# A change to a kernel

A Trainium2 kernel in raw Bass. Each change is traced through the code before it is run; then its result is given, and at the end why.

## The inputs

From the reference program:

~~~python
kernel_name = 'mk_adaln_ffn_d2_seqx_r4_3d198b'
~~~

The reference program's inputs, by name, type and shape:

~~~text
x: float32 [32, 64, 1024]
cond_128: float32 [32, 128]
fside_S_0: float32 [64]
L0_cond_W0: float32 [128, 128]
L0_cond_b0: float32 [128]
L0_cond_W1: float32 [128, 128]
L0_cond_b1: float32 [128]
L0_cond_W2: float32 [128, 8]
L0_cond_b2: float32 [8]
L0_cond_weight: float32 [8, 64, 64, 1]
L0_cond_bias_k: float32 [8, 64]
L0_ffn_weight: float32 [1024, 1024]
L0_ffn_bias: float32 [1024]
L0_ffn_gate_w: float32 [8, 1024]
L0_ffn_in_channel_scale: float32 [8, 1024]
L0_ffn_out_channel_scale: float32 [8, 1024]
L1_cond_weight: float32 [64, 16, 9]
L1_cond_c_weight: float32 [64, 128]
L1_ffn_W: float32 [1024, 1024]
L1_ffn_b: float32 [1024]
L1_ffn_Wq: float32 [256, 1024]
L1_ffn_Wk: float32 [256, 1024]
L1_ffn_A: float32 [8, 16, 1024]
L1_ffn_Bm: float32 [8, 1024, 16]
~~~

## The kernel

This version passes the check below. Parts that the changes do not touch are left out, as marked.

~~~python
from contextlib import ExitStack
import concourse.bass as bass
from concourse import mybir
F32 = mybir.dt.float32
F32R = mybir.dt.float32r
ALU = mybir.AluOpType
ACT = mybir.ActivationFunctionType
AX = mybir.AxisListType
P = 128
B, S, H = 32, 64, 1024
TILES = B * S // P
PAIRS = TILES // 2
L8 = H // P
HALF = 512
E = 8
K8 = 8
R = 16
DK = 32
GROUPS, CG, TAPS = 4, 16, 9
NBG = 2 * GROUPS
NB = P + 1
NQK = 2 * E * DK
NA = E * R
NH = (NQK + NA) // 2
NW = 2 * NH + HALF
EP = 32
C_W0, C_CT, C_B0, C_B1 = 0, 128, 160, 161
C_W1, C_W2, C_CW = 162, 290, 298
C_GATE, C_ID, C_SEL = 362, 618, 746
C_RLO, C_SLO, C_SSG = 754, 755, 756
C_END = 757
PRODUCTS = ((0, 0), (0, 1), (1, 0))
TURN_AT, BLOCK_AT, SUM_AT, CONV0_AT = 7, 18, 26, 8
SIGNS_FIRST = 4
LORA_AT = 11
R_B2, R_FS, R_BK = 0, 8, 72
R_HALF, R_TILE, R_END = 136, 264, 392
def adaln_ffn_kernel(nc, x, consts, rows, mix, wsign, scales, bias0, toep, wearly, wlate, bm, bias1, out):
    x1_dram = nc.dram_tensor("x1_scratch", (TILES * P, H), F32, kind="Internal").ap()
    rows_dram = nc.dram_tensor("token_rows_scratch", (2, B, S), F32, kind="Internal").ap()
    aggb_row = rows_dram[0:1].rearrange("a b s -> a (b s)")
    ctx_row = rows_dram[1:2].rearrange("a b s -> a (b s)")
    ctx = ExitStack()
    with ctx:
        def sb(name, shape, dt=F32):
            return ctx.enter_context(nc.sbuf_tensor(name, shape, dt))
        def sem(name):
            return ctx.enter_context(nc.semaphore(name))
        def sems(name):
            return [sem(f"{name}{p}") for p in range(2)]
        cst = sb("cst", [P, C_END])
        rws = sb("rws", [64, R_END])
        late = sb("late", [P, 2 * L8 * HALF], F32R)
        early = sb("early", [P, 2, L8, NW], F32R)
        lora = sb("lora", [P, 2, H], F32R)
        band = sb("band", [P, 2 * GROUPS, P])
        late_raw = sb("late_raw", [P, 2, H])
        stage = sb("stage", [P, 2, NW])
        scale_w = sb("scale_w", [P, HALF], F32R)
        parts = sb("parts", [P, 2, 2, L8, P], F32R)
        y_t = sb("y_t", [P, 2, L8, P])
        work = sb("work", [P, 3, H])
        xs = sb("xs", [P, 2, H])
        raw = sb("raw", [P, 2, NBG, NB])
        mix_w = sb("mix_w", [P, S, K8])
        weighted = sb("weighted", [P, S, K8])
        agg = sb("agg", [P, 2, S])
        att_bc = sb("att_bc", [P, TILES, K8])
        bias_bc = sb("bias_bc", [P, H])
        row_bc = sb("row_bc", [P, 2, P])
        routing = sb("routing", [P, P])
        routing_hi = sb("routing_hi", [P, P], F32R)
# ... lines 73 to 78 left out
        hid = sb("hid", [P, 2, B])
        att = sb("att", [B, 64])
        att_t = sb("att_t", [K8, B])
        tok_rows = sb("tok_rows", [B, 2, S])
        signs = late[:, :].rearrange("p (c n) -> p c n", c=L8)
        wlate_s = late[:, :].rearrange("p (a c n) -> p a c n", a=2, c=L8)
        z_t = y_t[:, 0, :, :]
        os_sb = work[:, 0, :]
        resid = work[:, 1:3, :]
        sign_src = [stage[:, 0, 0:H], stage[:, 1, 0:H], late_raw[:, 0, :], late_raw[:, 1, :], os_sb,
                    band[:, :, :].rearrange("p a n -> p (a n)"), resid[:, 0, :], resid[:, 1, :]]
        att_tiles = wh[0:B, :].rearrange("b (t k) -> b t k", t=TILES)
        att_rep = qk[0:K8, :, :].rearrange("k a n -> k (a n)").rearrange("k (b r) -> k b r", b=4)
        late_src = [late_raw[:, 0, :], late_raw[:, 1, :], stage[:, 1, 0:H], xs[:, 0, :]]
        ident = cst[:, C_ID:C_ID + P]
        bank = [ctx.enter_context(nc.psum_tensor(f"bank{k}", [P, HALF], F32)) for k in range(8)]
        consts_loaded = [sem(f"consts_loaded{k}") for k in range(3)]
        rows_loaded = sem("rows_loaded")
        mix_loaded = sem("mix_loaded")
        scales_loaded = sem("scales_loaded")
        bias0_loaded = sem("bias0_loaded")
        bias1_loaded = sem("bias1_loaded")
        x_loaded = sems("x_loaded")
        x_again_loaded = sems("x_again_loaded")
        aggb_loaded = sems("aggb_loaded")
        ctx_loaded = sems("ctx_loaded")
        stage_loaded = sems("stage_loaded")
        stage_hi = sems("stage_hi")
        stage_lo = sems("stage_lo")
# ... lines 108 to 110 left out
        ctx_done = sem("ctx_done")
        att_step = sem("att_step")
        att_exp = sem("att_exp")
        att_turned = sem("att_turned")
        att_t_ready = sem("att_t_ready")
        aggb_done = sem("aggb_done")
        tok_rows_ready = sem("tok_rows_ready")
        att_rep_ready = sem("att_rep_ready")
        att_tiled = sem("att_tiled")
        att_spread = sem("att_spread")
        att_bc_ready = sem("att_bc_ready")
        first_rows_done = sem("first_rows_done")
        first_rows_ready = sem("first_rows_ready")
        sign_loaded = [sem(f"sign_loaded{c}") for c in range(L8)]
        signs_ready = sem("signs_ready")
        agg_weighted = sem("agg_weighted")
        agg_ready = sem("agg_ready")
# ... lines 128 to 181 left out
        def tile_rows(dram, t):
            return dram[bass.ds(t * P, P), :]
        @block.sync
        def _(sp):
            def load_x(i, p):
                sp.dma_start(xs[:, p, :], tile_rows(x, 2 * i + p)).then_inc(x_loaded[p], 16)
            def load_row(row, i, p, loaded):
                src = row[0:1, bass.ds((2 * i + p) * P, P)]
                sp.dma_start(row_bc[:, p, :], src.broadcast_to([P, P])).then_inc(loaded[p], 16)
            def load_stage(p, src, n):
                sp.dma_start(stage[:, p, 0:n], src).then_inc(stage_loaded[p], 16)
            def load_consts(k, lo, hi):
                sp.dma_start(cst[:, lo:hi], consts[:, lo:hi]).then_inc(consts_loaded[k], 16)
            def load_sign(c):
                sp.dma_start(sign_src[c], wsign[:, c, :]).then_inc(sign_loaded[c], 16)
            load_consts(0, C_W0, C_W1)
            sp.dma_start(rws[:, :], rows).then_inc(rows_loaded, 16)
            load_consts(2, C_GATE, C_END)
            load_x(0, 0)
            for c in range(3):
                load_sign(c)
            sp.dma_start(bias_bc[:, 0:HALF], scales).then_inc(scales_loaded, 16)
            load_sign(3)
            load_x(0, 1)
            for c in range(4, L8):
                load_sign(c)
            sp.wait_ge(tok_rows_ready, 2)
            sp.dma_start(rows_dram.rearrange("a b s -> b a s"), tok_rows[:, :, :]).then_inc(rows_stored, 16)
            def load_next(i, p, biased):
                sp.wait_ge(y_biased, biased)
                load_x(i, p)
                load_row(aggb_row, i, p, aggb_loaded)
            def load_again(i, p):
                sp.dma_start(resid[:, p, :], tile_rows(x, 2 * i + p)).then_inc(x_again_loaded[p], 16)
            sp.wait_ge(rows_stored, 16)
            load_next(1, 0, 2)
            for p in range(2):
                sp.wait_ge(signs_ready, 7 + p)
                load_again(0, p)
            sp.wait_ge(scale_ready, 1)
            sp.dma_start(bias_bc[:, :], bias0.broadcast_to([P, H])).then_inc(bias0_loaded, 16)
            load_next(1, 1, 4)
            late_pairs = wlate.rearrange("q (k c) n -> k q (c n)", c=2)
# ... lines 225 to 230 left out
            def store_x1(i, p):
                sp.wait_ge(x1_ready, 4 * i + 2 * p + 2)
                sp.dma_start(tile_rows(x1_dram, 2 * i + p), resid[:, p, :]).then_inc(x1_stored[p], 16)
            def replace_x1(i, p):
                store_x1(i, p)
                sp.wait_ge(x1_stored[p], 16 * (i + 1))
                load_again(i + 1, p)
            def next_chunk(i):
                sp.wait_ge(stage_hi[0], i + 1)
                sp.wait_ge(stage_lo[0], i + 1)
                load_stage(0, wearly[:, bass.ds(i + 1, 1), :].rearrange("p a n -> p (a n)"), NW)
# ... lines 242 to 254 left out
            sp.dma_start(stage[:, 1, 0:H], late_pairs[2]).then_inc(late_loaded[2], 16)
            sp.wait_ge(y_done, 2 * TILES - 2)
            sp.dma_start(xs[:, 0, :], late_pairs[3]).then_inc(late_loaded[3], 16)
            for p in range(2):
# ... lines 259 to 262 left out
            def load_raw(i, p):
                sp.wait_ge(x1_stored[p], 16 * (i + 1))
                src = tile_rows(x1_dram, 2 * i + p).rearrange("(n c) (l q) -> l c n q", c=CG, l=L8)
                half = L8 // 2
                for lo in range(2):
                    for l in range(half):
                        part = (lo * half + l) * CG
                        at = 1 - lo
                        sp.dma_start(raw[part:part + CG, p, :, at:at + P],
                                     src[(1 - lo) * half + l]).then_inc(raw_loaded[p], 16)
# ... lines 273 to 275 left out
            replace_x1(last - 1, 1)
            sp.wait_ge(xb_ready, 2 * TILES)
            sp.dma_start(bias_bc[:, :], bias1.broadcast_to([P, H])).then_inc(bias1_loaded, 16)
            store_x1(last, 0)
            store_x1(last, 1)
            def load_resid(i, p):
                sp.dma_start(resid[:, p, :], tile_rows(x1_dram, 2 * i + p)).then_inc(resid_loaded[p], 16)
# ... lines 283 to 285 left out
            def store_out(i, p, both):
                sp.wait_ge(out_ready, both)
                sp.dma_start(tile_rows(out, 2 * i + p), resid[:, p, :]).then_inc(out_stored[p], 16)
# ... lines 289 to 295 left out
                    sp.wait_ge(out_stored[p], 16 * (i + 1))
                    load_resid(i + 1, p)
            store_out(last, 0, 4 * last + 2)
            for h in range(2):
                sp.wait_ge(out_ready, 4 * last + 3 + h)
                cols = slice(h * HALF, (h + 1) * HALF)
                sp.dma_start(tile_rows(out, TILES - 1)[:, cols], resid[:, 1, cols]).then_inc(out_stored[1], 16)
            for p in range(2):
                sp.wait_ge(out_stored[p], 16 * (PAIRS + p))
        @block.tensor
        def _(pe):
            mm = nc.tensor.matmul
            pe.wait_ge(consts_loaded[0], 16)
            mm(bank[0][:, 0:B], cst[:, C_W0:C_W0 + P], cst[:, C_CT:C_CT + B], start=True, stop=True).then_inc(mlp_done, 1)
            pe.wait_ge(consts_loaded[1], 16)
            pe.wait_ge(mlp_act, 1)
            mm(bank[0][:, B:2 * B], cst[:, C_W1:C_W1 + P], hid[:, 0, :], start=True, stop=True).then_inc(mlp_done, 1)
            pe.wait_ge(mlp_act, 2)
            mm(bank[2][0:B, 0:K8], hid[:, 1, :], cst[:, C_W2:C_W2 + K8], start=True, stop=True).then_inc(mlp_done, 1)
            mm(bank[7][0:B, 0:S], cst[:, C_CT:C_CT + B], cst[:, C_CW:C_CW + S], start=True, stop=True).then_inc(ctx_done, 1)
            pe.wait_ge(consts_loaded[2], 16)
            pe.wait_ge(att_tiled, 1)
            mm(bank[2][:, 0:P], rws[0:B, R_HALF:R_HALF + P], wh[0:B, :], start=True, stop=True).then_inc(att_spread, 1)
            nc.tensor.transpose(bank[3][0:K8, 0:B], att[:, 32:32 + K8], ident[0:B, 0:B]).then_inc(att_turned, 1)
            bias_k = rws[0:K8, R_BK:R_BK + S]
            pe.wait_ge(att_t_ready, 1)
            mm(bank[5][0:B, 0:S], att_t[:, :], bias_k, start=True, stop=True).then_inc(aggb_done, 1)
            pe.wait_ge(att_rep_ready, 1)
            for b in range(4):
                last = mm(bank[4][:, b * S:(b + 1) * S], att_rep[:, b, :], bias_k, start=True, stop=True)
            last.then_inc(first_rows_done, 1)
            def inputs_of_y(i, p):
                pe.wait_ge(x_loaded[p], 16 * (i + 1))
                pe.wait_ge(agg_ready, 2 * i + p + 1)
            def product_y(i, p):
                for c in range(L8):
                    for b in range(2):
                        for g in range(2):
                            at = c * P + g * S
                            rows = slice(b * S, (b + 1) * S)
                            made = mm(bank[b][g * S:(g + 1) * S, c * S:(c + 1) * S], xs[rows, p, at:at + S],
                                      agg[rows, p, :], start=True, stop=True)
                        if c == L8 - 1:
                            made.then_inc(y_done, 1)
            def product_logits(i, p, first_tile=False):
                pe.wait_ge(y_biased, 4 * i + 2 * p + 2)
                if not first_tile:
                    pe.wait_ge(gate_exp, 2 * i + p)
                for c in range(L8):
                    at = slice(EP * (c % 4), EP * (c % 4) + EP)
                    made = mm(bank[2][at, 0:P], cst[:, C_GATE + c * EP:C_GATE + (c + 1) * EP], y_t[:, p, c, :],
                              start=(c < 4), stop=(c >= 4))
                made.then_inc(logits_made, 1)
            def sum_logits(i, p, first_tile=False):
                pe.wait_ge(logits_copied, 2 * i + p + 1)
                if not first_tile:
                    pe.wait_ge(u_ready, 4 * i + 2 * p - 1)
                mm(bank[2][:, 0:E], logits_t[:, :], cst[:, C_SEL:C_SEL + E], start=True, stop=True).then_inc(logits_done, 1)
            def turn_routing(i, p, first_tile=False):
                pe.wait_ge(routing_ready, 2 * i + p + 1)
                if not first_tile:
                    pe.wait_ge(u_ready, 4 * i + 2 * p)
                nc.tensor.transpose(bank[3][:, 0:P], routing[:, :], ident).then_inc(routing_turned, 1)
            def product_scales(i, p, first_tile=False, copied=1):
                pe.wait_ge(routing_split, 2 * i + p + 1)
                pe.wait_ge(logits_copied, 2 * i + p + copied)
                if not first_tile:
                    pe.wait_ge(out_scale_ready, 4 * i + 2 * p)
                for c in range(4):
                    for h in range(2):
                        rows = slice(32 * h, 32 * h + 32)
                        made = mm(bank[2 + h][:, c * P:(c + 1) * P], scale_w[rows, c * P:(c + 1) * P],
                                  routing_t[rows, :], start=True, stop=True)
                        if c == 3:
                            made.then_inc(in_scale_done, 1)
                    if c < 2:
                        rows = slice(64 + 32 * c, 96 + 32 * c)
                        mm(bank[6 + c][:, :], routing_t[rows, :], scale_w[rows, :], start=True,
                           stop=True).then_inc(out_scale_done, 1)
            def ffn0_step(i, p, k, first_tile=False):
                h, c, a = k // 16, k % 16 // 8 * 4 + k % 4, k % 8 // 4
                if k in (0, 8):
                    pe.wait_ge(u_hi, 4 * i + 2 * p + 1 + k // 8)
                if k in (4, 12):
                    pe.wait_ge(u_lo, 4 * i + 2 * p + 1 + k // 8)
                if k % 16 == 0 and not first_tile:
                    pe.wait_ge(scaled, 4 * i + 2 * p - 1 + h)
                if first_tile and h == 0 and a == 0:
                    pe.wait_ge(signs_ready, c + 1)
                last = mm(bank[4 + h][:, :], parts[:, p, a, c, :], signs[:, c, h * HALF:(h + 1) * HALF],
                          start=(k % 16 == 0), stop=(k % 16 == 15))
                if k % 16 == 15:
                    last.then_inc(ffn0_done, 1)
            inputs_of_y(0, 0)
            product_y(0, 0)
            inputs_of_y(0, 1)
            product_logits(0, 0, True)
            product_y(0, 1)
            sum_logits(0, 0, True)
            turn_routing(0, 0, True)
            pe.wait_ge(scale_ready, 1)
            product_scales(0, 0, True)
            def period0(i, p, one, two=None, three=None):
                for k in range(32):
                    if k == TURN_AT:
                        turn_routing(*one)
                    if k == BLOCK_AT:
                        if three:
                            inputs_of_y(*three)
                        if two:
                            product_logits(*two)
                        if three:
                            product_y(*three)
                        product_scales(*one, copied=2 if two else 1)
                    if k == SUM_AT and two:
                        sum_logits(*two)
                    ffn0_step(i, p, k)
            for k in range(32):
                if k == 6:
                    pe.wait_ge(u_ready, 1)
                    product_logits(0, 1)
                if k == 10:
                    inputs_of_y(1, 0)
                    sum_logits(0, 1)
                    product_y(1, 0)
                if k == 16:
                    turn_routing(0, 1)
                if k == 22:
                    inputs_of_y(1, 1)
                    product_logits(1, 0)
                    product_y(1, 1)
                    product_scales(0, 1, copied=2)
                if k == 28:
                    sum_logits(1, 0)
                ffn0_step(0, 0, k, True)
            period0(0, 1, (1, 0), (1, 1), (2, 0))
            with pe.Fori(1, PAIRS - 2) as i:
# ... lines 433 to 438 left out
            def inputs_of_conv(i, p):
                pe.wait_ge(raw_loaded[p], (i + 1) * (16 * L8))
            def product_conv(p, other):
                low, high = slice(0, S), slice(S, P)
                steps = ((low, 1, slice(0, P)), (high, 0, slice(0, P)), (low, 0, low), (high, 1, high))
                for n in range(NBG):
                    for k, (rows, s, cols) in enumerate(steps):
                        into = (bank[n // 4], bank[other + n // 4])[k % 2]
                        at = (n % 4) * P
# ... lines 448 to 453 left out
            for k in range(32):
                if k == CONV0_AT:
                    pe.wait_ge(y_biased, 2 * TILES)
                    pe.wait_ge(band_loaded, 16)
                    pe.wait_ge(pads_zeroed, 2)
                    pe.wait_ge(u_ready, 2 * TILES)
                    inputs_of_conv(0, 0)
                    product_conv(0, 2)
                ffn0_step(last_i, 1, k)
            def z_step(dst, w, p, k, close=True):
                c, (a, b) = k // 3, PRODUCTS[k % 3]
                return mm(dst, parts[:, p, a, c, :], w(b, c), start=(k == 0), stop=(close and k == 23))
            def period1(i, p, ni, q, late_ready=None):
                pe.wait_ge(z_hi, 4 * i + 2 * p + 2)
                pe.wait_ge(z_lo, 4 * i + 2 * p + 2)
                for h in range(2):
                    for k in range(24):
                        if h == 1 and k == 12 and ni is not None:
                            inputs_of_conv(ni, q)
                            if late_ready:
                                pe.wait_ge(out_scale_ready, 2 * TILES)
                            else:
                                pe.wait_ge(out_ready, 4 * i + 2 * p)
# ... lines 477 to 480 left out
                if late_ready:
                    pe.wait_ge(scaled, 2 * TILES)
                o = [bank[4 + 2 * p], bank[5 + 2 * p]]
                for k in range(24):
# ... lines 485 to 490 left out
                def add_lora(h):
                    for k, (a, b) in enumerate(PRODUCTS):
                        last = mm(o[h][:, :], wh_t[:, a, :], lora[:, b, h * HALF:(h + 1) * HALF],
                                  start=False, stop=(k == 2))
                    last.then_inc(ffn1_done, 1)
# ... lines 496 to 506 left out
            pe.wait_ge(z_biased, 2)
            pe.wait_ge(u_ready, 2 * TILES)
            period1(0, 0, 0, 1, True)
            def gates(i, p):
                pe.wait_ge(qk_mult, 2 * i + p)
                pe.wait_ge(z_biased, 4 * i + 2 * p + 2)
# ... lines 513 to 516 left out
                    gates(i, p)
                    pe.wait_ge(out_ready, 4 * i + 2 * p - 2)
                    period1(i, p, i + p, 1 - p)
            gates(last_i, 0)
            pe.wait_ge(out_ready, 4 * last_i - 2)
            period1(last_i, 0, last_i, 1)
            gates(last_i, 1)
            pe.wait_ge(out_ready, 4 * last_i)
            period1(last_i, 1, None, None)
        @block.scalar
        def _(act):
            do = nc.scalar.activation
            act.dma_start(cst[:, C_W1:C_GATE], consts[:, C_W1:C_GATE]).then_inc(consts_loaded[1], 16)
            act.dma_start(mix_w[:, :, :], mix).then_inc(mix_loaded, 16)
            for k in range(2):
                act.wait_ge(mlp_done, k + 1)
                do(hid[:, k, :], bank[0][:, k * B:(k + 1) * B], ACT.Gelu,
                   bias=cst[:, C_B0 + k:C_B0 + k + 1]).then_inc(mlp_act, 1)
            act.wait_ge(att_step, 2)
            do(att[:, 16:16 + K8], att[:, 0:K8], ACT.Exp, bias=att[:, 8:9], accum_out=att[:, 9:10]).then_inc(att_exp, 1)
            act.wait_ge(att_turned, 1)
            do(att_t[:, :], bank[3][0:K8, 0:B], ACT.Copy).then_inc(att_t_ready, 1)
            do(att_rep[:, :, :], bank[3][0:K8, 0:4].rearrange("k (b a) -> k b a", a=1).broadcast_to([K8, 4, P]),
               ACT.Copy).then_inc(att_rep_ready, 1)
            act.wait_ge(first_rows_done, 1)
            do(row_bc[:, :, :].rearrange("p a n -> p (a n)"), bank[4][:, 0:2 * P], ACT.Copy).then_inc(first_rows_ready, 1)
            def take_signs(c):
                act.wait_ge(sign_loaded[c], 16)
                do(signs[:, c, :], sign_src[c], ACT.Sign).then_inc(signs_ready, 1)
            for c in range(SIGNS_FIRST - 1):
                take_signs(c)
            act.wait_ge(scales_loaded, 16)
            do(scale_w[:, :], bias_bc[:, 0:HALF], ACT.Copy, scale=cst[:, C_SSG:C_SSG + 1]).then_inc(scale_hi, 1)
            take_signs(SIGNS_FIRST - 1)
            def copy_logits(i, p):
                act.wait_ge(logits_made, 2 * i + p + 1)
                do(logits_t[:, :], bank[2][:, 0:P], ACT.Copy).then_inc(logits_copied, 1)
            def gate_exps(i, p):
                act.wait_ge(gate_max, 2 * i + p + 1)
                do(gate[:, 8:16], bank[2][:, 0:E], ACT.Exp, bias=gate[:, 0:1], accum_out=gate[:, 1:2]).then_inc(gate_exp, 1)
            def spread_routing(i, p):
                act.wait_ge(gate_rcp, 2 * i + p + 1)
                do(routing[:, :].rearrange("p (a e) -> p a e", e=E),
                   gate[:, 8:16].rearrange("p (a e) -> p a e", a=1).broadcast_to([P, P // E, E]), ACT.Copy,
                   scale=gate[:, 4:5]).then_inc(routing_ready, 1)
            def round_routing(i, p):
                act.wait_ge(routing_turned, 2 * i + p + 1)
                do(routing_hi[:, :], bank[3][:, 0:P], ACT.Copy).then_inc(routing_rounded, 1)
            def round_parts(i, p, src, ready, done, cols, halves=(0, 1)):
                for h in halves:
                    act.wait_ge(ready, 4 * i + 2 * p + h + 1)
                    do(cols(parts[:, p, 0], h), cols(src, h), ACT.Copy).then_inc(done, 1)
            by_block = lambda a, h: a[:, 4 * h:4 * h + 4, :]
            by_token = lambda a, h: a[:, :, 64 * h:64 * h + 64]
            def copy_out_scale(i, p, h, reused=True):
                act.wait_ge(out_scale_done, 4 * i + 2 * p + h + 1)
                if reused:
                    act.wait_ge(x1_ready, 4 * i + 2 * p - 1 + h)
                do(os_sb[:, h * HALF:(h + 1) * HALF], bank[6 + h][:, :], ACT.Copy).then_inc(out_scale_ready, 1)
            def round_stage(p, n, loaded, dst):
                act.wait_ge(stage_loaded[p], loaded)
                do(dst, stage[:, p, 0:n], ACT.Copy).then_inc(stage_hi[p], 1)
            def round_u(i, p, fresh=False):
                if not fresh:
                    act.wait_ge(ffn0_done, 4 * i + 2 * p - 2)
                round_parts(i, p, y_t[:, p], u_ready, u_hi, by_block)
            copy_logits(0, 0)
            take_signs(SIGNS_FIRST)
            gate_exps(0, 0)
            spread_routing(0, 0)
            take_signs(SIGNS_FIRST + 1)
            round_routing(0, 0)
            take_signs(SIGNS_FIRST + 2)
            act.wait_ge(signs_ready, SIGNS_FIRST + 3)
            round_u(0, 0, True)
            take_signs(SIGNS_FIRST + 3)
            copy_out_scale(0, 0, 0, False)
            copy_out_scale(0, 0, 1, False)
            copy_logits(0, 1)
            gate_exps(0, 1)
            spread_routing(0, 1)
            act.wait_ge(signs_ready, L8)
            round_routing(0, 1)
            copy_logits(1, 0)
            round_u(0, 1, True)
            gate_exps(1, 0)
            spread_routing(1, 0)
            copy_out_scale(0, 1, 0)
            round_stage(1, H, 16, lora[:, 0, :])
            def period0(i, p, one, two=None, chunk=None):
                if one:
                    round_routing(*one)
                copy_out_scale(i, p, 1)
                if chunk is not None:
                    round_stage(0, NW, (chunk + 1) * 16, early[:, 0, bass.ds(chunk, 1), :].rearrange("p a n -> p (a n)"))
                if two:
                    copy_logits(*two)
                if one:
                    round_u(*one)
                if two:
                    gate_exps(*two)
                    spread_routing(*two)
                if one:
                    copy_out_scale(*one, 0)
            period0(0, 1, (1, 0), (1, 1), 0)
            with act.Fori(1, PAIRS - 1) as i:
                period0(i, 0, (i, 1), (i + 1, 0))
                period0(i, 1, (i + 1, 0), (i + 1, 1), i)
            last = PAIRS - 1
            period0(last, 0, (last, 1))
            period0(last, 1, None, None, last)
            act.wait_ge(ffn0_done, 2 * TILES - 2)
            round_parts(0, 0, z_t, z_biased, z_hi, by_token)
            act.wait_ge(ffn0_done, 2 * TILES)
            for k in range(4):
                act.wait_ge(late_loaded[k], 16)
                do(wlate_s[:, 0, 2 * k:2 * k + 2, :].rearrange("p c n -> p (c n)"), late_src[k],
                   ACT.Copy).then_inc(late_hi, 1)
            def period1(i, p, ni, q):
                nq, n0 = NQK // 2, NH - NQK // 2
                act.wait_ge(qk_done, 4 * i + 2 * p + 1)
                do(qk[:, 0, 0:n0], bank[2][:, nq:NH], ACT.Copy).then_inc(k_copied, 1)
                act.wait_ge(qk_done, 4 * i + 2 * p + 2)
                do(qk[:, 0, n0:nq], bank[3][:, 0:nq - n0], ACT.Copy).then_inc(k_copied, 1)
                act.wait_ge(score_max, 4 * i + 2 * p + 2)
                do(gate[:, 16:24], gate[:, 24:32], ACT.Exp, bias=gate[:, 2:3], scale=float(DK) ** -0.5,
                   accum_out=gate[:, 3:4]).then_inc(score_exp, 1)
                if ni is not None:
                    round_parts(ni, q, z_t, z_biased, z_hi, by_token, (0,))
                act.wait_ge(wh_turned, 2 * i + p + 1)
                do(wh_t[:, 0, :], bank[3][:, NH:NH + P], ACT.Copy).then_inc(wh_hi, 1)
                if ni is not None:
                    round_parts(ni, q, z_t, z_biased, z_hi, by_token, (1,))
            with act.Fori(0, PAIRS - 1) as i:
                period1(i, 0, i, 1)
                period1(i, 1, i + 1, 0)
            last = PAIRS - 1
            period1(last, 0, last, 1)
            period1(last, 1, None, None)
        @block.vector
        def _(dve):
            v = nc.vector
            v.memset(raw[0:64, :, :, 0:1], 0.0).then_inc(pads_zeroed, 1)
            v.memset(raw[64:128, :, :, P:NB], 0.0).then_inc(pads_zeroed, 1)
            dve.wait_ge(rows_loaded, 16)
            dve.wait_ge(mlp_done, 3)
            v.tensor_tensor(att[:, 0:K8], bank[2][0:B, 0:K8], rws[0:B, R_B2:R_B2 + K8], ALU.add).then_inc(att_step, 1)
            dve.wait_ge(att_step, 1)
            v.tensor_reduce(att[:, 8:9], att[:, 0:K8], AX.X, ALU.max, negate=True).then_inc(att_step, 1)
            dve.wait_ge(att_exp, 1)
            v.reciprocal(att[:, 10:11], att[:, 9:10]).then_inc(att_step, 1)
            dve.wait_ge(att_step, 3)
            v.tensor_scalar(att[:, 32:32 + K8], att[:, 16:16 + K8], att[:, 10:11], None, ALU.mult).then_inc(att_step, 1)
            dve.wait_ge(att_step, 4)
            v.tensor_tensor(att_tiles, att[:, 32:32 + K8].rearrange("b (t k) -> b t k", t=1).broadcast_to([B, TILES, K8]),
                            rws[0:B, R_TILE:R_TILE + P].rearrange("b (t k) -> b t k", t=TILES), ALU.mult).then_inc(att_tiled, 1)
            dve.wait_ge(att_spread, 1)
            v.tensor_copy(att_bc[:, :, :].rearrange("p t k -> p (t k)"), bank[2][:, 0:P]).then_inc(att_bc_ready, 1)
            def mix_kernels(i, p, first_tile=False):
                t = 2 * i + p
                if not first_tile:
                    dve.wait_ge(agg_ready, t)
                v.tensor_tensor(weighted[:, :, :], mix_w[:, :, :], att_bc[:, bass.ds(t, 1), :].broadcast_to([P, S, K8]),
                                ALU.mult).then_inc(agg_weighted, 1)
                dve.wait_ge(agg_weighted, t + 1)
                v.tensor_reduce(agg[:, p, :], weighted[:, :, :], AX.X, ALU.add).then_inc(agg_ready, 1)
            dve.wait_ge(mix_loaded, 16)
            dve.wait_ge(att_bc_ready, 1)
            mix_kernels(0, 0, True)
            dve.wait_ge(ctx_done, 1)
            v.tensor_tensor(tok_rows[:, 1, :], bank[7][0:B, 0:S], rws[0:B, R_FS:R_FS + S], ALU.add).then_inc(tok_rows_ready, 1)
            dve.wait_ge(aggb_done, 1)
            v.tensor_copy(tok_rows[:, 0, :], bank[5][0:B, 0:S]).then_inc(tok_rows_ready, 1)
            def add_mix_bias(i, p, first_tiles=False):
                if first_tiles:
                    dve.wait_ge(first_rows_ready, 1)
                else:
                    dve.wait_ge(aggb_loaded[p], 16 * i)
                    dve.wait_ge(u_lo, 4 * i + 2 * p - 2)
                for b in range(2):
                    dve.wait_ge(y_done, 4 * i + 2 * p + b + 1)
                    tokens = slice(b * S, (b + 1) * S)
                    v.tensor_tensor(y_t[:, p, :, tokens], bank[b][:, :].rearrange("p (c t) -> p c t", c=L8),
                                    row_bc[:, p:p + 1, tokens].broadcast_to([P, L8, S]), ALU.add).then_inc(y_biased, 1)
            def route_max(i, p):
                dve.wait_ge(logits_done, 2 * i + p + 1)
                v.tensor_reduce(gate[:, 0:1], bank[2][:, 0:E], AX.X, ALU.max, negate=True).then_inc(gate_max, 1)
            def route_sum(i, p):
                dve.wait_ge(gate_exp, 2 * i + p + 1)
                v.reciprocal(gate[:, 4:5], gate[:, 1:2]).then_inc(gate_rcp, 1)
            def split_routing(i, p):
                dve.wait_ge(routing_rounded, 2 * i + p + 1)
                v.scalar_tensor_tensor(routing_t[:, :], routing_hi[:, :].bitcast(F32), cst[:, C_RLO:C_RLO + 1],
                                       bank[3][:, 0:P], ALU.mult, ALU.add).then_inc(routing_split, 1)
            def scale_in(i, p):
                for h in range(2):
                    dve.wait_ge(in_scale_done, 4 * i + 2 * p + h + 1)
                    y_h = y_t[:, p, 4 * h:4 * h + 4, :]
                    v.tensor_tensor(y_h, bank[2 + h][:, :].rearrange("p (c t) -> p c t", c=4), y_h,
                                    ALU.mult).then_inc(u_ready, 1)
            def take_rest(i, p, src, rounded, done, cols, halves=(0, 1)):
                for h in halves:
                    dve.wait_ge(rounded, 4 * i + 2 * p + h + 1)
                    v.tensor_tensor(cols(parts[:, p, 1], h), cols(src, h), cols(parts[:, p, 0], h).bitcast(F32),
                                    ALU.subtract).then_inc(done, 1)
            def scale_out(i, p, h):
                dve.wait_ge(ffn0_done, 4 * i + 2 * p + h + 1)
                dve.wait_ge(out_scale_ready, 4 * i + 2 * p + h + 1)
                o = os_sb[:, h * HALF:(h + 1) * HALF]
                v.tensor_tensor(o, bank[4 + h][:, :], o, ALU.mult).then_inc(scaled, 1)
            by_block = lambda a, h: a[:, 4 * h:4 * h + 4, :]
            by_token = lambda a, h: a[:, :, 64 * h:64 * h + 64]
            def rest_of_u(i, p, h):
                take_rest(i, p, y_t[:, p], u_hi, u_lo, by_block, (h,))
            add_mix_bias(0, 0, True)
            dve.wait_ge(scale_hi, 1)
            v.scalar_tensor_tensor(scale_w[:, :], bias_bc[:, 0:HALF], cst[:, C_SLO:C_SLO + 1], scale_w[:, :].bitcast(F32),
                                   ALU.mult, ALU.add).then_inc(scale_ready, 1)
            mix_kernels(0, 1)
            route_max(0, 0)
            route_sum(0, 0)
            split_routing(0, 0)
            scale_in(0, 0)
            rest_of_u(0, 0, 0)
            add_mix_bias(0, 1, True)
            rest_of_u(0, 0, 1)
            mix_kernels(1, 0)
            route_max(0, 1)
            route_sum(0, 1)
            mix_kernels(1, 1)
            add_mix_bias(1, 0)
            split_routing(0, 1)
# ... lines 749 to 754 left out
            add_mix_bias(1, 1)
            mix_kernels(2, 0)
            def period0(i, p, before, one, two=None, three=None, four=None):
                scale_out(*before, 1)
                split_routing(*one)
                if four:
                    mix_kernels(*four)
                scale_out(i, p, 0)
                scale_in(*one)
                rest_of_u(*one, 0)
                if two:
                    route_max(*two)
                rest_of_u(*one, 1)
                if two:
                    route_sum(*two)
                if three:
                    add_mix_bias(*three)
# ... lines 772 to 780 left out
            def add_context(i, p, other, halves=(0, 1)):
# ... lines 782 to 784 left out
                for h in halves:
# ... lines 786 to 792 left out
                    v.tensor_tensor(zt, by_group(bank[other + h]), zt, ALU.add).then_inc(z_biased, 1)
            dve.wait_ge(u_lo, 2 * TILES)
            add_context(0, 0, 2)
            take_rest(0, 0, z_t, z_hi, z_lo, by_token)
            scale_out(last, 1, 0)
            scale_out(last, 1, 1)
            def rest_of_late(k):
                dve.wait_ge(late_hi, k + 1)
                cols = slice(2 * k, 2 * k + 2)
                hi, lo = (wlate_s[:, a, cols, :].rearrange("p c n -> p (c n)") for a in range(2))
                v.tensor_tensor(lo, late_src[k], hi.bitcast(F32), ALU.subtract).then_inc(late_lo, 1)
            rest_of_late(1)
            rest_of_late(3)
            def period1(i, p, ni, q):
                t1 = 2 * i + p + 1
                dve.wait_ge(k_copied, 2 * t1)
                v.tensor_tensor(qk[:, 1, :], bank[2][:, 0:NQK // 2], qk[:, 0, :], ALU.mult).then_inc(qk_mult, 1)
                dve.wait_ge(qk_mult, t1)
                v.tensor_reduce(gate[:, 24:32], qk[:, 1, :].rearrange("p (e d) -> p e d", e=E), AX.X,
                                ALU.add).then_inc(scores_ready, 1)
                dve.wait_ge(scores_ready, t1)
                v.tensor_reduce(gate[:, 5:6], gate[:, 24:32], AX.X, ALU.max, negate=True).then_inc(score_max, 1)
                dve.wait_ge(score_max, 2 * t1 - 1)
                v.tensor_scalar(gate[:, 2:3], gate[:, 5:6], float(DK) ** -0.5, None, ALU.mult).then_inc(score_max, 1)
                dve.wait_ge(score_exp, t1)
                v.reciprocal(gate[:, 6:7], gate[:, 3:4]).then_inc(score_rcp, 1)
                dve.wait_ge(score_rcp, t1)
                w = gate[:, 16:24].rearrange("p (e a) -> p e a", a=1).broadcast_to([P, E, R])
                v.scalar_tensor_tensor(wh[:, :].rearrange("p (e r) -> p e r", e=E), w, gate[:, 6:7],
                                       bank[3][:, NH - NA:NH].rearrange("p (e r) -> p e r", e=E),
                                       ALU.mult, ALU.mult).then_inc(wh_ready, 1)
                if ni is not None:
                    add_context(ni, q, 4 + 2 * q, (0,))
# ... lines 826 to 843 left out
        def _(pool):
            g = nc.gpsimd
            def add_bias0(i, p):
                pool.wait_ge(x_again_loaded[p], 16 * (i + 1))
                g.tensor_tensor(resid[:, p, :], resid[:, p, :], bias_bc[:, :], ALU.add).then_inc(xb_ready, 2)
            def make_x1(i, p, h):
                pool.wait_ge(xb_ready, 4 * i + 2 * p + 2)
                pool.wait_ge(scaled, 4 * i + 2 * p + h + 1)
                cols = slice(h * HALF, (h + 1) * HALF)
                g.tensor_tensor(resid[:, p, cols], os_sb[:, cols], resid[:, p, cols], ALU.add).then_inc(x1_ready, 1)
            def rest_of_stage(p, n, rounded, dst, hi):
                pool.wait_ge(stage_hi[p], rounded)
                g.tensor_tensor(dst, stage[:, p, 0:n], hi.bitcast(F32), ALU.subtract).then_inc(stage_lo[p], 1)
            def period0(before, now, chunk=None):
                make_x1(*before, 1)
                add_bias0(*now)
                if chunk is not None:
                    hi, lo = (early[:, a, bass.ds(chunk, 1), :].rearrange("p a n -> p (a n)") for a in range(2))
                    rest_of_stage(0, NW, chunk + 1, lo, hi)
                make_x1(*now, 0)
            pool.wait_ge(u_lo, 2)
            pool.wait_ge(bias0_loaded, 16)
            add_bias0(0, 0)
            make_x1(0, 0, 0)
            period0((0, 0), (0, 1), 0)
            rest_of_stage(1, H, 1, lora[:, 1, :], lora[:, 0, :])
            with pool.Fori(1, PAIRS) as i:
                period0((i - 1, 1), (i, 0))
                period0((i, 0), (i, 1), i)
            last = PAIRS - 1
            make_x1(last, 1, 1)
            for k in (0, 2):
                pool.wait_ge(late_hi, k + 1)
                hi, lo = (wlate_s[:, a, 2 * k:2 * k + 2, :].rearrange("p c n -> p (c n)") for a in range(2))
                g.tensor_tensor(lo, late_src[k], hi.bitcast(F32), ALU.subtract).then_inc(late_lo, 1)
            pool.wait_ge(bias1_loaded, 16)
            def add_bias1(i, p):
                pool.wait_ge(resid_loaded[p], 16 * (i + 1))
                g.tensor_tensor(resid[:, p, :], resid[:, p, :], bias_bc[:, :], ALU.add).then_inc(resid_ready, 1)
            with pool.Fori(0, PAIRS - 1) as i:
                for p in range(2):
                    add_bias1(i, p)
            add_bias1(last, 0)
            add_bias1(last, 1)
_INS = ["x", "consts", "rows", "mix", "wsign", "scales", "bias0", "toep", "wearly", "wlate", "bm", "bias1"]
def lay_out(a):
# ... lines 890 to 895 left out
    consts = z(P, C_END)
# ... lines 897 to 906 left out
    rows = z(64, R_END)
# ... lines 908 to 916 left out
    mix = np.tile(f["L0_cond_weight"].reshape(K8, S, S).transpose(2, 1, 0), (2, 1, 1))
    scales = np.concatenate([np.tile(perm(f[name], 1)[:, h * HALF:(h + 1) * HALF], (4, 1))
# ... lines 919 to 934 left out
def kernel(**inputs):
# ... lines 936 to 941 left out
    for name in _INS:
        a = np.ascontiguousarray(given[name])
        arrays[f"in_{name}"] = a
        args.append(nc.dram_tensor(f"in_{name}", a.shape, mybir.dt.from_np(a.dtype), kind="ExternalInput").ap())
    out = nc.dram_tensor("out_tokens", (TILES * P, H), F32, kind="ExternalOutput").ap()
# ... lines 947 to 951 left out
~~~

## The check

Each version is built for the chip and then run in the instruction-level simulator with its race detector on. The run must end, and the outputs must be finite and agree with the reference within bounds. A version can fail by a data race, a semaphore race, a deadlock, NaN or inf, wrong values, a read of memory that it has not written, or a refusal by the build. The simulator fills memory that was never written with NaN and refuses most reads of bytes that still belong to an earlier tile. The race detector takes semaphore waits and drains, with what follows from them, as order. Queue order serves between TensorE's matmuls and transposes, except in the row-tile case below; on another engine it does not order a compute instruction's write after an earlier compute instruction's read, whatever the distance. It also counts as data races, when nothing orders them, two engines on one PSUM bank and 32-partition quadrant, reads included; two matmuls from different row tiles of one tiling mode into one bank and quadrant; and two Pool instructions in which different Q7 cores both read or both write the same 16 partitions, the cores being counted from each operand's start partition. A wait on an engine's compute instruction covers its earlier compute instructions. Most reads of SBUF or PSUM bytes last written under another tensor's name are refused, padding included.

## Change 1, to the kernel above

~~~diff
--- before.py
+++ after.py
@@ -31,7 +31,6 @@
 C_END = 757
 PRODUCTS = ((0, 0), (0, 1), (1, 0))
 TURN_AT, BLOCK_AT, SUM_AT, CONV0_AT = 7, 18, 26, 8
-SIGNS_FIRST = 4
 LORA_AT = 11
 R_B2, R_FS, R_BK = 0, 8, 72
 R_HALF, R_TILE, R_END = 136, 264, 392
@@ -92,6 +91,7 @@
         late_src = [late_raw[:, 0, :], late_raw[:, 1, :], stage[:, 1, 0:H], xs[:, 0, :]]
         ident = cst[:, C_ID:C_ID + P]
         bank = [ctx.enter_context(nc.psum_tensor(f"bank{k}", [P, HALF], F32)) for k in range(8)]
+        idle_operand_cleared = sem("idle_operand_cleared")
         consts_loaded = [sem(f"consts_loaded{k}") for k in range(3)]
         rows_loaded = sem("rows_loaded")
         mix_loaded = sem("mix_loaded")
@@ -195,13 +195,14 @@
             def load_sign(c):
                 sp.dma_start(sign_src[c], wsign[:, c, :]).then_inc(sign_loaded[c], 16)
             load_consts(0, C_W0, C_W1)
-            sp.dma_start(rws[:, :], rows).then_inc(rows_loaded, 16)
+            load_consts(1, C_W1, C_GATE)
             load_consts(2, C_GATE, C_END)
             load_x(0, 0)
-            for c in range(3):
+            for c in range(2):
                 load_sign(c)
             sp.dma_start(bias_bc[:, 0:HALF], scales).then_inc(scales_loaded, 16)
-            load_sign(3)
+            for c in range(2, 4):
+                load_sign(c)
             load_x(0, 1)
             for c in range(4, L8):
                 load_sign(c)
@@ -305,6 +306,11 @@
         @block.tensor
         def _(pe):
             mm = nc.tensor.matmul
+            def keep_busy(operand, *columns):
+                for n in columns:
+                    mm(bank[6][:, 0:n], operand[:, 0:P], operand[:, 0:n], start=True, stop=True)
+            pe.wait_ge(idle_operand_cleared, 1)
+            keep_busy(weighted[:, :, :].rearrange("p s k -> p (s k)"), HALF, P)
             pe.wait_ge(consts_loaded[0], 16)
             mm(bank[0][:, 0:B], cst[:, C_W0:C_W0 + P], cst[:, C_CT:C_CT + B], start=True, stop=True).then_inc(mlp_done, 1)
             pe.wait_ge(consts_loaded[1], 16)
@@ -313,17 +319,23 @@
             pe.wait_ge(mlp_act, 2)
             mm(bank[2][0:B, 0:K8], hid[:, 1, :], cst[:, C_W2:C_W2 + K8], start=True, stop=True).then_inc(mlp_done, 1)
             mm(bank[7][0:B, 0:S], cst[:, C_CT:C_CT + B], cst[:, C_CW:C_CW + S], start=True, stop=True).then_inc(ctx_done, 1)
+            keep_busy(cst, 2 * P)
             pe.wait_ge(consts_loaded[2], 16)
+            keep_busy(cst, 2 * P)
             pe.wait_ge(att_tiled, 1)
             mm(bank[2][:, 0:P], rws[0:B, R_HALF:R_HALF + P], wh[0:B, :], start=True, stop=True).then_inc(att_spread, 1)
+            pe.wait_ge(att_step, 4)
             nc.tensor.transpose(bank[3][0:K8, 0:B], att[:, 32:32 + K8], ident[0:B, 0:B]).then_inc(att_turned, 1)
             bias_k = rws[0:K8, R_BK:R_BK + S]
+            def first_rows(p):
+                pe.wait_ge(att_rep_ready, p + 1)
+                for b in range(2 * p, 2 * p + 2):
+                    last = mm(bank[4][:, b * S:(b + 1) * S], att_rep[:, b, :], bias_k, start=True, stop=True)
+                last.then_inc(first_rows_done, 1)
+            keep_busy(cst, P // 2)
+            first_rows(0)
             pe.wait_ge(att_t_ready, 1)
             mm(bank[5][0:B, 0:S], att_t[:, :], bias_k, start=True, stop=True).then_inc(aggb_done, 1)
-            pe.wait_ge(att_rep_ready, 1)
-            for b in range(4):
-                last = mm(bank[4][:, b * S:(b + 1) * S], att_rep[:, b, :], bias_k, start=True, stop=True)
-            last.then_inc(first_rows_done, 1)
             def inputs_of_y(i, p):
                 pe.wait_ge(x_loaded[p], 16 * (i + 1))
                 pe.wait_ge(agg_ready, 2 * i + p + 1)
@@ -388,11 +400,14 @@
                     last.then_inc(ffn0_done, 1)
             inputs_of_y(0, 0)
             product_y(0, 0)
+            first_rows(1)
+            keep_busy(cst, P)
+            product_logits(0, 0, True)
+            sum_logits(0, 0, True)
             inputs_of_y(0, 1)
-            product_logits(0, 0, True)
             product_y(0, 1)
-            sum_logits(0, 0, True)
             turn_routing(0, 0, True)
+            keep_busy(cst, P, P)
             pe.wait_ge(scale_ready, 1)
             product_scales(0, 0, True)
             def period0(i, p, one, two=None, three=None):
@@ -526,7 +541,7 @@
         @block.scalar
         def _(act):
             do = nc.scalar.activation
-            act.dma_start(cst[:, C_W1:C_GATE], consts[:, C_W1:C_GATE]).then_inc(consts_loaded[1], 16)
+            act.dma_start(rws[:, :], rows).then_inc(rows_loaded, 16)
             act.dma_start(mix_w[:, :, :], mix).then_inc(mix_loaded, 16)
             for k in range(2):
                 act.wait_ge(mlp_done, k + 1)
@@ -535,19 +550,25 @@
             act.wait_ge(att_step, 2)
             do(att[:, 16:16 + K8], att[:, 0:K8], ACT.Exp, bias=att[:, 8:9], accum_out=att[:, 9:10]).then_inc(att_exp, 1)
             act.wait_ge(att_turned, 1)
+            def repeat_first(p):
+                pair = bank[3][0:K8, 2 * p:2 * p + 2].rearrange("k (b a) -> k b a", a=1)
+                do(att_rep[:, 2 * p:2 * p + 2, :], pair.broadcast_to([K8, 2, P]), ACT.Copy).then_inc(att_rep_ready, 1)
+            def copy_first(p):
+                act.wait_ge(first_rows_done, p + 1)
+                do(row_bc[:, p, :], bank[4][:, p * P:(p + 1) * P], ACT.Copy).then_inc(first_rows_ready, 1)
+            repeat_first(0)
             do(att_t[:, :], bank[3][0:K8, 0:B], ACT.Copy).then_inc(att_t_ready, 1)
-            do(att_rep[:, :, :], bank[3][0:K8, 0:4].rearrange("k (b a) -> k b a", a=1).broadcast_to([K8, 4, P]),
-               ACT.Copy).then_inc(att_rep_ready, 1)
-            act.wait_ge(first_rows_done, 1)
-            do(row_bc[:, :, :].rearrange("p a n -> p (a n)"), bank[4][:, 0:2 * P], ACT.Copy).then_inc(first_rows_ready, 1)
+            repeat_first(1)
+            copy_first(0)
             def take_signs(c):
                 act.wait_ge(sign_loaded[c], 16)
                 do(signs[:, c, :], sign_src[c], ACT.Sign).then_inc(signs_ready, 1)
-            for c in range(SIGNS_FIRST - 1):
+            for c in range(2):
                 take_signs(c)
             act.wait_ge(scales_loaded, 16)
             do(scale_w[:, :], bias_bc[:, 0:HALF], ACT.Copy, scale=cst[:, C_SSG:C_SSG + 1]).then_inc(scale_hi, 1)
-            take_signs(SIGNS_FIRST - 1)
+            copy_first(1)
+            take_signs(2)
             def copy_logits(i, p):
                 act.wait_ge(logits_made, 2 * i + p + 1)
                 do(logits_t[:, :], bank[2][:, 0:P], ACT.Copy).then_inc(logits_copied, 1)
@@ -581,15 +602,15 @@
                     act.wait_ge(ffn0_done, 4 * i + 2 * p - 2)
                 round_parts(i, p, y_t[:, p], u_ready, u_hi, by_block)
             copy_logits(0, 0)
-            take_signs(SIGNS_FIRST)
             gate_exps(0, 0)
             spread_routing(0, 0)
-            take_signs(SIGNS_FIRST + 1)
             round_routing(0, 0)
-            take_signs(SIGNS_FIRST + 2)
-            act.wait_ge(signs_ready, SIGNS_FIRST + 3)
+            take_signs(3)
+            take_signs(4)
+            act.wait_ge(signs_ready, 5)
             round_u(0, 0, True)
-            take_signs(SIGNS_FIRST + 3)
+            for c in range(5, L8):
+                take_signs(c)
             copy_out_scale(0, 0, 0, False)
             copy_out_scale(0, 0, 1, False)
             copy_logits(0, 1)
@@ -656,6 +677,7 @@
         @block.vector
         def _(dve):
             v = nc.vector
+            v.memset(weighted[:, :, :], 0.0).then_inc(idle_operand_cleared, 1)
             v.memset(raw[0:64, :, :, 0:1], 0.0).then_inc(pads_zeroed, 1)
             v.memset(raw[64:128, :, :, P:NB], 0.0).then_inc(pads_zeroed, 1)
             dve.wait_ge(rows_loaded, 16)
@@ -666,10 +688,10 @@
             dve.wait_ge(att_exp, 1)
             v.reciprocal(att[:, 10:11], att[:, 9:10]).then_inc(att_step, 1)
             dve.wait_ge(att_step, 3)
+            v.scalar_tensor_tensor(att_tiles, att[:, 16:16 + K8].rearrange("b (t k) -> b t k", t=1).broadcast_to([B, TILES, K8]),
+                                   att[:, 10:11], rws[0:B, R_TILE:R_TILE + P].rearrange("b (t k) -> b t k", t=TILES),
+                                   ALU.mult, ALU.mult).then_inc(att_tiled, 1)
             v.tensor_scalar(att[:, 32:32 + K8], att[:, 16:16 + K8], att[:, 10:11], None, ALU.mult).then_inc(att_step, 1)
-            dve.wait_ge(att_step, 4)
-            v.tensor_tensor(att_tiles, att[:, 32:32 + K8].rearrange("b (t k) -> b t k", t=1).broadcast_to([B, TILES, K8]),
-                            rws[0:B, R_TILE:R_TILE + P].rearrange("b (t k) -> b t k", t=TILES), ALU.mult).then_inc(att_tiled, 1)
             dve.wait_ge(att_spread, 1)
             v.tensor_copy(att_bc[:, :, :].rearrange("p t k -> p (t k)"), bank[2][:, 0:P]).then_inc(att_bc_ready, 1)
             def mix_kernels(i, p, first_tile=False):
@@ -685,11 +707,12 @@
             mix_kernels(0, 0, True)
             dve.wait_ge(ctx_done, 1)
             v.tensor_tensor(tok_rows[:, 1, :], bank[7][0:B, 0:S], rws[0:B, R_FS:R_FS + S], ALU.add).then_inc(tok_rows_ready, 1)
+            mix_kernels(0, 1)
             dve.wait_ge(aggb_done, 1)
             v.tensor_copy(tok_rows[:, 0, :], bank[5][0:B, 0:S]).then_inc(tok_rows_ready, 1)
             def add_mix_bias(i, p, first_tiles=False):
                 if first_tiles:
-                    dve.wait_ge(first_rows_ready, 1)
+                    dve.wait_ge(first_rows_ready, p + 1)
                 else:
                     dve.wait_ge(aggb_loaded[p], 16 * i)
                     dve.wait_ge(u_lo, 4 * i + 2 * p - 2)
@@ -732,7 +755,6 @@
             dve.wait_ge(scale_hi, 1)
             v.scalar_tensor_tensor(scale_w[:, :], bias_bc[:, 0:HALF], cst[:, C_SLO:C_SLO + 1], scale_w[:, :].bitcast(F32),
                                    ALU.mult, ALU.add).then_inc(scale_ready, 1)
-            mix_kernels(0, 1)
             route_max(0, 0)
             route_sum(0, 0)
             split_routing(0, 0)
~~~

### Trace

1. Hunks in order.
- `SIGNS_FIRST` removed; semaphore `idle_operand_cleared` added.
- SP: issues `load_consts(1, C_W1, C_GATE)` instead of the `rws` load; `scales` load moves before sign 2.
- PE: `keep_busy` matmuls into `bank[6]`, from `weighted` (n = 512, 128), then from `cst` (n = 256, 256, 64, 128, 128, 128); `pe.wait_ge(att_step, 4)` before the transpose; `first_rows(p)` splits the four `bank[4]` matmuls; `product_logits(0, 0)` and `sum_logits(0, 0)` move before `product_y(0, 1)`.
- ACT: issues the `rws` load; `repeat_first(p)` and `copy_first(p)` split the `att_rep` and `row_bc` copies; `take_signs` calls reordered.
- DVE: memset of `weighted`; `att_tiles` made by one `scalar_tensor_tensor`; `mix_kernels(0, 1)` earlier; `first_rows_ready` waited to `p + 1`.

2. First `keep_busy`: `weighted` is [128, 64, 8], 512 fp32 per partition. lhsT is columns 0:128, rhs 0:512, output one full bank. The memset writes all of it and increments `idle_operand_cleared`, on which PE waits. Is the PE read ordered before `mix_kernels(0, 0)` overwrites `weighted`? DVE passes `dve.wait_ge(mlp_done, 3)`, incremented by later matmuls, and a wait on an engine's compute instruction covers its earlier compute instructions. The memset itself is covered by DVE's own wait on `att_step`. Closed.

3. `keep_busy(cst, 2 * P)`: rhs is `cst[:, 0:256]`. Load 0 writes columns 0:162 and load 1 columns 162:362. The first such call follows `pe.wait_ge(consts_loaded[0], 16)` and `pe.wait_ge(consts_loaded[1], 16)`, so all 256 columns have landed. The later calls read no more than 256 columns.

4. `bank[6]` is next written by `product_scales(0, 0)`: `mm(bank[6 + c][:, :], routing_t[rows, :], ...)` with c = 0, rows 64:96, `start=True`, a 32-row tile. The filler matmuls just before use all 128 rows, a different tiling mode, so the check's row-tile rule does not apply and queue order serves. No other engine reads `bank[6]` before `out_scale_done` reaches 1, and that matmul overwrites all 512 columns.

5. DMA moves. Each load keeps its own semaphore, with one increment of 16. PE reads `rws` after `att_tiled`, which follows `dve.wait_ge(rows_loaded, 16)`. ACT reads `cst[:, C_SSG]` (column 756, load 2) after `att_turned`, which follows PE's wait on `consts_loaded[2]`.

6. The new `scalar_tensor_tensor`: inputs `att[:, 16:24]`, `att[:, 10:11]` and `rws[0:B, 264:392]` all start at partition 0, shapes [32, 16, 8]. The Trainium skill, "VectorE: DVE Perf Modes", says the back end refuses this instruction when start partitions differ; they agree. `att_step` 3 covers the reciprocal, `att_exp` 1 the exponentials. The value exp × reciprocal × mask equals the old one. `att_tiled` no longer covers `att[:, 32:40]`; the new `pe.wait_ge(att_step, 4)` does, the `tensor_scalar` being the fourth increment.

7. `att_rep` and `bank[3]`. ACT after `att_turned`: `repeat_first(0)` (`att_rep_ready` 1), `att_t` copy, `repeat_first(1)` (2). `first_rows(0)` waits 1 and reads b = 0, 1; `first_rows(1)` waits 2 and reads b = 2, 3. The regions match. The next write of `bank[3]`, `turn_routing(0, 0)`, comes after PE's wait for `att_rep_ready` 2, which covers all three reads.

8. `bank[4]`. `first_rows(0)` writes columns 0:128 on 128 partitions (`first_rows_done` 1). `copy_first(0)` waits 1 and reads `bank[4][:, 0:128]` on ACT (`first_rows_ready` 1). `first_rows(1)` writes columns 128:256 of the same bank, all four quadrants. Before the change, all four matmuls preceded the single copy. The Trainium skill, "PSUM — Partial Sum Buffer", states that different addresses in one bank and quadrant still collide. Is `copy_first(0)` ordered before `first_rows(1)`?

9. PE's waits after `first_rows(0)` and before the matmuls of `first_rows(1)`: `att_t_ready` 1, `x_loaded[0]` 16, `agg_ready` 1, `att_rep_ready` 2.
- `att_t_ready` 1 and `att_rep_ready` 2 come from ACT instructions issued before `copy_first(0)`; they cover earlier instructions only.
- `x_loaded[0]` comes from an SP DMA issued with no wait before it.
- `agg_ready` 1 comes from the reduce of `mix_kernels(0, 0)`. DVE's waits up to there are `rows_loaded`, `mlp_done`, `att_step`, `att_exp`, `att_spread`, `mix_loaded`, `att_bc_ready`, `agg_weighted`. Its wait on `first_rows_ready` is in `add_mix_bias(0, 0, True)`, later.
No chain runs from the copy to the matmuls.

10. The reverse order: `copy_first(0)` waits only for `first_rows_done` 1, incremented by the last matmul of `first_rows(0)`. Nothing of `first_rows(1)` is covered. The first PE wait that follows from `first_rows_ready` is `y_biased` 2 in `product_logits(0, 0)`, after `first_rows(1)`. So an ACT read and two PE writes of `bank[4]`, on the same quadrants, have no order either way. The check counts that as a data race.

11. `mix_kernels(0, 1)` moved: it waits `agg_ready` 1, so the reduce has read `weighted`; it writes `agg[:, 1, :]`, not yet read. Counts: `agg_weighted` 2, `agg_ready` 2, awaited by `inputs_of_y(0, 1)`. `product_y(0, 1)` rewrites banks 0 and 1 after PE's wait on `y_biased` 2.

12. `row_bc[:, 1, :]`: `copy_first(1)` waits `first_rows_done` 2; `add_mix_bias(0, 1, True)` waits `first_rows_ready` 2. `ffn0_step` k = 0 writes `bank[4]` after `u_hi` 1, a later ACT instruction, which covers both copies.

13. Signs. ACT order is 0, 1, 2, then 3, 4 after `round_routing(0, 0)`, then 5, 6, 7 after `round_u(0, 0)`; `signs_ready` still counts c + 1. `ffn0_step` k = 0 to 3 needs up to 4, and k = 8 to 11 needs up to 8. Signs 5 to 7 wait only on DMAs and precede `copy_logits(0, 1)`. `copy_out_scale(0, 0, 0)` writes `os_sb`, the source of sign 4; `act.wait_ge(signs_ready, 5)` precedes it. `load_again` waits 7 and 8 before overwriting `resid`. The load into `band` is among the lines left out.

14. Deadlock. `copy_first(1)` needs `first_rows(1)`, which needs `product_y(0, 0)` and `agg_ready` 1, all independent of later ACT work. `product_logits(0, 0)` needs `y_biased` 2, from `first_rows_ready` 1, `y_done` 2 and `aggb_done` 1. `route_max(0, 0)` follows `scale_hi`, issued before `copy_first(1)`. No cycle appears.

15. Weighing. The new operands are legal, written before they are read, and the counts agree. The one fault is in steps 8 to 10: `copy_first(0)` against `first_rows(1)` on `bank[4]`, unordered on every schedule and met early in the prologue. The forecast is a data race reported as a PSUM bank conflict.

Verdict before the run: it fails with a data race (chance of passing: 7 in 100).

### Result

The version failed with a data race.

~~~text
PsumBankConflict: PSUM bank conflict (core 0): PE WRITE(bank4) and the earlier Activation READ(bank4) both use PSUM bank 4, partitions 0-31, and nothing orders them: the earlier instruction is Activation instruction #9 and engine PE is only synchronized with Activation instructions through #8.
Prior Instruction I-2420 : ACT Activation wait:S[first_rows_done]>=1 out=[dt.float32@row_bc_set:[[256, 128], [1, 128]]] in=[dt.float32@bank4_set:[[512, 128], [1, 128]], 0, 1, 0] func=ActivationFunctionType.Copy  update:S[first_rows_ready]++1
Current Instruction I-468 :  PE Matmult wait:S[att_rep_ready]>=2 out=[dt.float32@bank4_set+128:[[512, 128], [1, 64]]] in=[dt.float32@rws_set+72:[[392, 8], [1, 64]], dt.float32@qk_set+256:[[512, 8], [1, 128]]] start_tensor_calc=True stop_tensor_calc=True tile_size=(32, 128) tile_position=(0, 0) 
~~~

## Trying a fix

Steps 8 to 10 found this fault: Activation instruction #9 is `copy_first(0)`, reading bank4; I-468 is the first matmul of `first_rows(1)`, whose wait `att_rep_ready` 2 reaches only #8, `repeat_first(1)`. PE needs `first_rows_ready` 1 before that call; this keeps the split.

~~~diff
--- before.py
+++ after.py
@@ -401,4 +401,5 @@
             inputs_of_y(0, 0)
             product_y(0, 0)
+            pe.wait_ge(first_rows_ready, 1)
             first_rows(1)
             keep_busy(cst, P)
~~~

The wait orders the ACT read of `bank[4]` before both matmuls of `first_rows(1)`. No cycle arises: `copy_first(0)` needs only `first_rows_done` 1, already issued by PE. The second increment of `first_rows_ready` follows `first_rows_done` 2, hence follows the new wait, and no count changes. The remaining risk is a second fault hidden by this one, most likely in the reordered signs against loads among the lines left out; the printed banks and counts look sound. Chance of passing: 89 in 100.

The patched version passed the check.

The run confirms that the wait orders `copy_first(0)` before `first_rows(1)` and that the check finds no further fault; the patched version was not run on a chip. The patch cures the fault. It rules out the overlap of the copy with the second round's matmuls, which is the fault itself, and keeps the rest of the change. Calling `copy_first(0)` before `repeat_first(1)` is another place to mend, since `att_rep_ready` 2 would then cover the copy (not run).

## Why change 1 failed

The deciding rule comes from the check and from the Trainium skill, "PSUM — Partial Sum Buffer": two engines on one bank and quadrant collide even on disjoint columns. Before the change, the single copy waited on `first_rows_done`, incremented by the last of all four matmuls.

A chip would be harmed whenever the two overlap in time: that page reports a `PSUM_COLLISION` error and wrong data for colliding reads (not run).

The trace in hindsight. Steps 8 to 10 decided it, and they hold. Step 1 misdescribes one move: `product_logits(0, 0)` already stood before `product_y(0, 1)`, and the change puts it before `inputs_of_y(0, 1)`; nothing in the verdict rests on that. Step 13 left the load into `band` to lines left out. The trace named no second fault, and none showed. The patched version keeps the filler matmuls in `bank[6]` before `product_scales(0, 0)` and passed, which agrees with step 4 as far as the check goes.

To carry over. When a batch of matmuls and the copy that empties their PSUM bank are split into rounds, check that each later round's matmul either is ordered against the earlier copy, before or after it, by waits that cover it, or uses another bank or other quadrants; disjoint columns of one bank and quadrant do not separate them.
